# A change to a kernel

A Trainium2 kernel in raw Bass. Each change is traced through the code before it is run; then its result is given, and at the end why.

## The inputs

From the reference program:

~~~python
kernel_name = 'mk_vit_tower_d1_tok_img768_r4_e8acd8'
~~~

The reference program's inputs, by name, type and shape:

~~~text
x: float32 [64, 3, 224, 224]
L0_tok_freq_weight_h: float32 [16]
L0_tok_freq_weight_w: float32 [9]
L0_tok_proj_w: float32 [192, 432]
L0_tok_proj_b: float32 [192]
L0_tok_cls_token: float32 [1, 1, 192]
L0_tok_position_embeddings: float32 [1, 197, 192]
L0_attn_A_re: float32 [192, 64]
L0_attn_A_im: float32 [192, 64]
L0_attn_B_mat: float32 [192, 64]
L0_attn_C_mat: float32 [192, 64]
L0_attn_delta: float32 [192]
L0_ffn_router_w: float32 [192, 8]
L0_ffn_w_gate: float32 [8, 192, 192]
L0_ffn_w_up: float32 [8, 192, 192]
L0_ffn_w_down: float32 [8, 192, 192]
L0_ffn_ws_gate: float32 [192, 768]
L0_ffn_ws_up: float32 [192, 768]
L0_ffn_ws_down: float32 [768, 192]
L0_ffn_sg_w: float32 [192, 1]
L0_ffn_sg_b: float32 [1]
~~~

## The kernel

This version passes the check below. Parts that the changes do not touch are left out, as marked.

~~~python
from contextlib import ExitStack
import numpy as np
import concourse.bass as bass
from concourse import mybir
F32 = mybir.dt.float32
F16 = mybir.dt.float16
U32 = mybir.dt.uint32
ALU = mybir.AluOpType
ACT = mybir.ActivationFunctionType
B, C, IMG, P = 64, 3, 224, 16
SIDE = IMG // P
NPATCH = SIDE * SIDE
HALF = NPATCH // 2
SEQ = NPATCH + 1
D = 192
# ... lines 16 to 19 left out
NST = 64
E, HE, HS = 8, 192, 768
# ... lines 22 to 34 left out
CG = 8
NCG = D // CG
TC = NPATCH
DQ = DH // 2
SKIP = KL - SEQ
RW = SKIP + 1 + HALF + TC
AREA = max(12 * GT, NPATCH * DQ)
NEARLY = AREA // (CG * TC)
NTOK = B * SEQ
BT, NT = 512, 4
LAST_NT = 3
NBLK = NTOK // BT + 1
# ... lines 47 to 50 left out
XW = 2 * D
RX = XW + 8
W_SHARED = 4 * HS + NSH * D
W_EXPERT = 4 * HE + 2 * D
W_COLS = W_SHARED + E * W_EXPERT
UNIT = BT
# ... lines 57 to 59 left out
XROWS = FILL + NFILL * UNIT
OUT_ROWS = NTOK + UNIT
NTILE = (NBLK - 1) * NT + LAST_NT
HELD = NPATCH * DQ // D
OWN = 8
# ... lines 65 to 73 stand in the diff
STRAIGHT = MIN_UNITS - 2
def pixel_fold():
    pairs, selfs = [], []
# ... lines 77 to 86 left out
def dft_constants():
    first, _, npairs, rest = pixel_fold()
# ... lines 89 to 139 left out
    at, step = n * CG * RW, (2 * RW, CG // 2)
# ... lines 141 to 144 left out
def embed(nc, io, u, area, taps, pairs, resid, mixed, consts, early_in, row_out, yc, spare, weights):
    with ExitStack() as ctx:
        def sb(name, shape, dt=F32):
            return ctx.enter_context(nc.sbuf_tensor(name, shape, dt))
        def sem(name):
            return ctx.enter_context(nc.semaphore(name))
# ... lines 151 to 177 left out
        parts = ((0, ready, slice(0, ready * CG // 2)), (ready, NCG, slice(128 - (NCG - ready) * CG // 2, 128)))
# ... lines 179 to 184 left out
        add = sb("add", [HALF, 2, D])
# ... lines 186 to 209 left out
        block = ctx.enter_context(nc.Block())
        @block.sync
        def _(sp):
# ... lines 213 to 272 left out
        def _(act):
# ... lines 274 to 362 left out
        def _(pool):
            def rstd(g):
                i = g % NH
                pool.wait_ge(s["ve_ready"], g + 1)
                if g >= NH:
                    pool.wait_ge(s["u_ready"], g - NH + 1)
                nc.gpsimd.tensor_tensor(rs[i][:], ve[i][:], mhalf[:], ALU.pow).then_inc(s["rs_ready"], 1)
                pool.wait_ge(s["rs_ready"], g + 1)
                nc.gpsimd.tensor_tensor(nb[i][:], nm[i][:], rs[i][:], ALU.mult).then_inc(s["nb_ready"], 1)
            nc.gpsimd.memset(zero[:], 0.0).then_inc(s["pool_ready"], 1)
            nc.gpsimd.memset(mhalf[:], -0.5).then_inc(s["pool_ready"], 1)
            pool.wait_ge(s["pool_ready"], 2)
            pool.wait_ge(s["cmv_ready"], 1)
            nc.gpsimd.tensor_scalar(cve[:], cmv[:, 1:2], EPS, None, ALU.add).then_inc(s["cve_ready"], 1)
            pool.wait_ge(s["cve_ready"], 1)
            nc.gpsimd.tensor_tensor(crs[:], cve[:], mhalf[0:3, 0], ALU.pow).then_inc(s["cve_ready"], 1)
            def pair(part):
                at = parts[part][2]
                pool.wait_ge(s["sp_in"], 16 * (5 + part))
                pool.wait_ge(s["es_ready"], NG // QG)
                nc.gpsimd.tensor_copy(paired[at].rearrange("p t w -> p w t"), raw[at]).then_inc(s["pool_ready"], 1)
            for g in range(NG):
                rstd(g)
                if g in (KG + NK - 2, NG - 2):
                    pool.wait_ge(s["nb_ready"], g + 1)
                    pair(int(g == NG - 2))
                    pool.wait_ge(s["pool_ready"], 3 + int(g == NG - 2))
        @block.tensor
        def _(pe):
# ... lines 392 to 401 left out
            def tap_products(g, m):
                half, n = divmod((g - KG) * GI + m, NCG // 2)
                part = slice(half * NST, (half + 1) * NST)
# ... lines 405 to 446 left out
        def _(dve):
            n = [0]
            def step(ins):
                n[0] += 1
                ins.then_inc(s["vector_done"], 1)
                dve.wait_ge(s["vector_done"], n[0])
# ... lines 453 to 549 left out
            def finish(g):
                i = g % NH
                if g >= NH and by_act(g) < GI:
                    dve.wait_ge(s[f"h_out{i}"], 32 * (g // NH))
                    dve.wait_ge(s["u_ready"], g - NH + 1)
                for m in range(GI - by_act(g)):
                    dve.wait_ge(s["tokens_ready"], GI * g + m + 1)
                    nc.vector.scalar_tensor_tensor(
                        out=h[i][:, m].rearrange("p k d -> p (k d)"), in0=ps[0:HALF, GI * (g % 2) + m, 0:2 * D],
                        scalar=1.0 / SCALE, in1=add[:].rearrange("p k d -> p (k d)"),
                        op0=ALU.mult, op1=ALU.add).then_inc(s["h_dve"], 1)
                for name, count in all_evictions(g):
                    if count:
                        dve.wait_ge(s[name], count)
                if g >= 1:
                    dve.wait_ge(s["mv_ready"], g)
                for n in range(2 * GI):
                    last = nc.vector.bn_stats(st[:, n], h[i][:, n // 2, n % 2])
                last.then_inc(s["stats_ready"], 1)
                dve.wait_ge(s["stats_ready"], g + 1)
                if g >= NH:
                    dve.wait_ge(s["nb_ready"], g - NH + 1)
                for n in range(2 * GI):
                    last = nc.vector.bn_aggr(mv[i][:, n], st[:, n])
                last.then_inc(s["mv_ready"], 1)
                dve.wait_ge(s["mv_ready"], g + 1)
                nc.vector.tensor_scalar(nm[i][:], mv[i][:, :, 0:1], -1.0, None, ALU.mult)
                nc.vector.tensor_scalar(ve[i][:], mv[i][:, :, 1:2], EPS, None, ALU.add).then_inc(s["ve_ready"], 1)
# ... lines 578 to 634 left out
def mix(nc, u, area, y_stored, pairs, mixed, early_in, row_out, spare, block_stored, io, weights):
    with ExitStack() as ctx:
        def sb(name, shape, dt=F32):
            return ctx.enter_context(nc.sbuf_tensor(name, shape, dt))
        def sem(name):
            return ctx.enter_context(nc.semaphore(name))
# ... lines 641 to 649 left out
        block = ctx.enter_context(nc.Block())
# ... lines 651 to 653 left out
        def _(sp):
            def load(n):
                if n < HG:
                    load_toeplitz(sp, pairs, early[n % NEARLY], n, early_in[n % NEARLY])
                else:
                    load_toeplitz(sp, pairs, t[n % NTAP], n, t_in[n % NTAP])
            for n in range(HG, HG + NTAP):
                load(n)
            for n in range(NEARLY, HG):
                sp.wait_ge(conv1, n - NEARLY + 1)
                load(n)
            for n in range(HG + NTAP, NCG):
                sp.wait_ge(conv1, n - NTAP + 1)
                load(n)
            for n in range(2):
                load_weights(sp, io, weights, n)
            sp.wait_ge(row_out, 16 * 4)
        @block.tensor
        def _(pe):
            for n in range(NCG):
                if n < HG:
                    tile = early[n % NEARLY]
                    pe.wait_ge(early_in[n % NEARLY], 32 * (n // NEARLY + 1))
                else:
                    tile = t[n % NTAP]
                    pe.wait_ge(t_in[n % NTAP], 32 * ((n - HG) // NTAP + 1))
                for bank, (done, used) in enumerate(((conv0, y0), (conv1, y1))):
                    if n >= 2:
                        pe.wait_ge(used, n - 1)
                    for c in range(2 * bank, 2 * bank + 2):
                        col = (c % 2) * TC
                        for q in range(2):
                            o = ps[q * B:(q + 1) * B, 2 * (n % 2) + bank, col:col + TC]
                            nc.tensor.matmul(o, u[0:HALF + 1, 0, :, channel(n, q, c)], tile[:, q, c // 2, ::-1, c % 2],
                                             start=True, stop=False)
                        for q in range(2):
                            o = ps[q * B:(q + 1) * B, 2 * (n % 2) + bank, col + HALF:col + TC]
                            last = nc.tensor.matmul(o, u[0:HALF, 1, :, channel(n, q, c)],
                                                    tile[0:HALF, q, c // 2, ::-1, c % 2][:, 0:HALF],
                                                    start=False, stop=True)
                    last.then_inc(done, 1)
# ... lines 695 to 700 left out
        def _(act):
            for n in range(NCG):
                if n == HG:
                    act.wait_ge(y0, HG)
                    act.wait_ge(y1, HG)
                    store_mixed(act, y[0], mixed, 0, block_stored, 0, FIRST_IMAGES)
                act.wait_ge(conv0, n + 1)
                nc.scalar.mul(out_view(n, 0), sums(n, 0), 1.0 / SCALE).then_inc(y0, 1)
            act.wait_ge(y0, NCG)
            act.wait_ge(y1, NCG)
            store_mixed(act, y[1], mixed, 1, block_stored, 0, BLOCK_IMAGES)
            store_mixed(act, y[1], mixed, 1, y_stored, BLOCK_IMAGES, FIRST_IMAGES)
        @block.vector
        def _(dve):
            for n in range(NCG):
                dve.wait_ge(conv1, n + 1)
                nc.vector.tensor_scalar(out_view(n, 1), sums(n, 1), 1.0 / SCALE, None, ALU.mult).then_inc(y1, 1)
# ... lines 718 to 720 left out
def load_weights(queue, io, weights, n):
    at, width = weight_pieces()[n]
    queue.dma_start(weights["stage"][n % 2][:, 0:width], io["w_all"][:, at:at + width]).then_inc(weights["in"][n % 2], 16)
def load_constants(nc, io, ctx):
    def sb(name, shape, dt=F32):
        return ctx.enter_context(nc.sbuf_tensor(name, shape, dt))
    k = {"w_r": sb("wrf", [128, 2, E + 1]),
# ... lines 728 to 733 left out
         "in": ctx.enter_context(nc.semaphore("const_in"))}
    return k
def feed_forward(nc, io, spare, area, block_stored, y_stored, weights, resid, mixed, routed, parts, out, consts):
    with ExitStack() as ctx:
        t = {"w": [ctx.enter_context(nc.sbuf_tensor(f"ffn_w_{n}", [128, W_COLS], F16)) for n in ("hi", "lo")],
             "ident": consts["ident"],
             "units": ctx.enter_context(nc.sbuf_tensor("units", [128, 2, NU], U32)),
             "expert": ctx.enter_context(nc.sbuf_tensor("expert", [128, NU], F32)),
             "pairs": ctx.enter_context(nc.sbuf_tensor("pairs", [128, 1], U32)),
             "xt": [ctx.enter_context(nc.sbuf_tensor(f"xt{i}", [128, 3, BT], F16)) for i in range(XR)],
# ... lines 744 to 752 stand in the diff
    w = t["w"]
    wa = [x[:, 0:2 * HS].rearrange("p (k h) -> p k h", k=2) for x in w]
    wb = [x[:, 2 * HS:4 * HS].rearrange("p (k h) -> p k h", k=2) for x in w]
    wd = [x[:, 4 * HS:W_SHARED].rearrange("p (m d) -> p m d", m=NSH) for x in w]
    return wa, wb, wd
def sums_of(t, b, nt):
    n = b * NT
# ... lines 760 to 771 stand in the diff
        wr = [sb(f"wr_{n}", [128, 2, E + 1], F16) for n in ("hi", "lo")]
        wrf, tri, ids, ctab = (consts[n] for n in ("w_r", "tri", "ids", "ctab"))
        ones = sb("ones", [128, 128], F16)
        fields, _ = table_fields()
        def const(name, shape="p n -> p n", **kw):
# ... lines 777 to 789 left out
        NR = 3
# ... lines 791 to 801 left out
        words = [x[:, :, XW // 2:RX // 2] for x in rows_w]
# ... lines 803 to 813 left out
        carry = sb("carry", [128, 1])
# ... lines 815 to 823 left out
        units = sb("units_of", [128, E])
# ... lines 825 to 830 left out
        rowf = sb("rowf", [128, NU])
        colf = sb("colf", [128, NU])
        pairs2 = sb("pairs2", [128, NU // 2])
        pairf = sb("pairf", [128, 1])
        sg = [sb(f"sg{i}", [128, BT]) for i in range(2)]
        hf = [sb(f"hf{i}", [128, BT]) for i in range(2)]
        hh = [sb(f"hh{i}", [128, BT], F16) for i in range(2)]
        hl = [sb(f"hl{i}", [128, BT], F16) for i in range(2)]
        psg = ctx.enter_context(nc.psum_tensor("psg", [128, 2, 512], F32))
        psu = ctx.enter_context(nc.psum_tensor("psu", [128, 2, 512], F32))
# ... lines 841 to 854 stand in the diff
        def schedule(body):
            at = 0
            for p, n in enumerate(PACE):
                body(p, at, n)
                at += n
            assert at == NSH * NOW
        def turn(p):
            return 2 if p and PACE[p - 1] == 4 else 1
# ... lines 863 to 870 stand in the diff
                    sp.dma_start(yin[q][:, 0:nt, c * DQ:(c + 1) * DQ],
                                 rows(mixed[c], b, nt)).then_inc(s[f"rows_in{q}"], 16)
            def stage_in(n):
                if n >= 2:
                    sp.wait_ge(s["stage_lo"], n - 1)
                load_weights(sp, io, weights, n)
            sp.wait_ge(block_stored, 64)
# ... lines 878 to 880 left out
            sp.wait_ge(y_stored, 32)
# ... lines 882 to 887 left out
            for b in range(NBLK - 2):
                sp.wait_ge(s["h2_ready"], b + 1)
                if (b + 3) * BT > FIRST_IMAGES * SEQ:
                    sp.wait_ge(s["spare_out"], 32)
                    sp.wait_ge(s["area_out"], 64)
# ... lines 893 to 899 left out
            sp.wait_ge(s["fill_ready"], 1)
            for n in range(NFILL):
                sp.dma_start(routed[FILL + n * UNIT:FILL + (n + 1) * UNIT].rearrange("(t p) d -> p t d", p=128),
                             fill).then_inc(s["fillers"], 16)
            sp.dma_start(out[NTOK:OUT_ROWS].rearrange("(t p) d -> p t d", p=128),
                         fill[:, :, 0:XW // 2].bitcast(F32)).then_inc(s["fillers"], 16)
            sp.wait_ge(s["base_ready"], 1)
            for e in range(E):
                at = nc.sync.value_load(base_u[0:1, e:e + 1], min_val=e * CAP, max_val=e * CAP + NTOK)
# ... lines 909 to 916 stand in the diff
                    if c == 2 and b:
                        pe.wait_ge(s["ranks_read"], b)
                    for t in range(nt):
                        o = px16[c // 2][:, (c % 2) * BT + t * 128:(c % 2) * BT + (t + 1) * 128]
                        last = nc.tensor.transpose(o, xs[b % NR][:, t, c * 128:(c + 1) * 128], ident[:])
# ... lines 922 to 933 left out
            def ranks(b):
                pe.wait_ge(s["oh_ready"], b + 1)
# ... lines 936 to 953 left out
            def down(c):
# ... lines 955 to 966 left out
                last.then_inc(s["down"], 1)
            pe.wait_ge(consts["in"], 96)
            pe.wait_ge(s["wr_ready"], 1)
# ... lines 970 to 972 left out
            pe.wait_ge(s["stage_lo"], 3)
            def body(p, at, n):
                for i in range(n):
# ... lines 976 to 979 left out
                    if c == 2:
                        pe.wait_ge(s["stage_lo"], 4)
                    if c >= 2:
                        down(c - 2)
                    if i == 2 and p + 1 < NBLK:
                        transposes(p + 1, tiles(p + 1))
                    if i == 3 and p + 1 < NBLK:
                        router(p + 1, tiles(p + 1))
# ... lines 988 to 995 stand in the diff
            nc.scalar.copy(wr[0][:], wrf[:]).then_inc(s["wrf_hi"], 1)
            def normal(b, nt):
# ... lines 998 to 1003 left out
            def x_high(b, nt):
                act.wait_ge(s["xn_ready"], b + 1)
                if b >= NR:
                    act.wait_ge(s["xt_ps"], 2 * (b - NR) + 2)
                    act.wait_ge(s[f"sent{b % NR}"], SENT * (b // NR))
                nc.scalar.copy(xs[b % NR][:, 0:nt, 0:D], xn[:, 0:nt]).then_inc(s["xhi_ready"], 1)
            def x_out(b, nt):
# ... lines 1011 to 1018 left out
                nc.scalar.copy(xt[b % XR][:, 2, 0:nt * 128], px16[1][:, 0:nt * 128]).then_inc(s["xt_a"], 1)
# ... lines 1020 to 1032 left out
            def stage_high(n):
                at, width = pieces[n]
                act.wait_ge(staged[n % 2], 16 * (n // 2 + 1))
                nc.scalar.mul(w[0][:, at:at + width], stage[n % 2][:, 0:width], SCALE).then_inc(s["stage_hi"], 1)
# ... lines 1037 to 1042 left out
            def body(p, at, n):
                r = p + 1
                for i in range(n):
# ... lines 1046 to 1049 left out
                    if i == 0 and r < NBLK:
                        normal(r, tiles(r))
                        x_high(r, tiles(r))
                    if i == 1:
                        tanh(p, tiles(p))
                    if i == 2 and r < NBLK:
                        x_out(r, tiles(r))
                    if i == 3 and staged_at(p):
# ... lines 1058 to 1065 stand in the diff
            nc.gpsimd.memset(oh[:], 0.0).then_inc(s["memsets"], 1)
            pool.wait_ge(s["memsets"], 4)
            def rstd(b, nt):
# ... lines 1069 to 1083 left out
            def send(b, t):
                q = b % NR
                if t == 0:
                    pool.wait_ge(s["slots_ready"], b + 1)
                    if b:
                        pool.wait_ge(s["carried"], b)
                    nc.gpsimd.tensor_tensor(carry[:], eps[:, 0], eps[:, 0], ALU.add).then_inc(s["carried"], 1)
                for k in range(2):
                    nc.gpsimd.indirect_dma_start(
                        out=routed[:, :], out_offset=bass.IndirectOffsetOnAxis(ap=slot[q][:, k, t:t + 1], axis=0),
                        in_=rows_w[q][:, t, :], in_offset=None, bounds_check=XROWS - 1,
                        oob_is_err=False).then_inc(s[f"sent{q}"], 16)
# ... lines 1096 to 1099 left out
            def body(p, at, n):
                a = p + 2
                if p == NBLK - 1:
                    pool.wait_ge(s["stage_lo"], len(pieces))
                    nc.gpsimd.memset(fill.bitcast(F32), 0.0).then_inc(s["fill_clear"], 1)
                send(p, 0)
                send(p, 1)
                if a < NBLK:
                    rstd(a, tiles(a))
                send(p, 2)
                if a < NBLK:
                    x_low(a, tiles(a))
# ... lines 1112 to 1122 stand in the diff
            nc.vector.tensor_tensor(wr[1][:], wrf[:], wr[0][:], ALU.subtract).then_inc(s["wr_ready"], 1)
            def add(b, q, nt):
                dve.wait_ge(s[f"rows_in{q}"], 40 * (b - q) + 80)
                if b * NT >= OWN:
                    early = b * NT < OWN + SPARE
                    dve.wait_ge(s["spare_out" if early else "area_out"], 32 if early else 64)
# ... lines 1129 to 1143 left out
            def step(ins, b, k):
                ins.then_inc(s["route"], 1)
                dve.wait_ge(s["route"], ROUTE * b + k)
# ... lines 1147 to 1167 left out
                    nc.vector.tensor_tensor(oh[:, 0:NT], hot[:, 0], hot[:, 1], ALU.add).then_inc(s["oh_ready"], 1)
                else:
                    nc.vector.tensor_tensor(both[:], hot[:, 0], hot[:, 1], ALU.add).then_inc(s["last_block"], 1)
                    dve.wait_ge(s["last_block"], 1)
                    mask = valid[:, 1].unsqueeze(2).to_broadcast([128, NT, E])
                    nc.vector.tensor_tensor(oh[:, 0:NT], both[:], mask, ALU.mult).then_inc(s["oh_ready"], 1)
# ... lines 1174 to 1204 left out
                    nc.vector.tensor_tensor(slotf[:, :, 0:nt], slotf[:, :, 0:nt], away, ALU.add).then_inc(s["last_block"], 1)
# ... lines 1206 to 1208 left out
                nc.vector.tensor_copy(slot[q][:, :, 0:nt], slotf[:, :, 0:nt]).then_inc(s["slots_ready"], 1)
            def unit_table():
                k = [1]
                def step(ins):
                    k[0] += 1
                    ins.then_inc(s["table"], 1)
                    dve.wait_ge(s["table"], k[0])
                X = mybir.AxisListType.X
                nc.vector.tensor_copy(base_u[:], base[:]).then_inc(s["base_ready"], 1)
# ... lines 1218 to 1232 left out
                step(nc.vector.tensor_reduce(rowf[:], gj[:], op=ALU.add, axis=X))
                step(nc.vector.tensor_scalar(t["expert"][:], t["expert"][:], 1.0, None, ALU.subtract))
                nc.vector.scalar_tensor_tensor(out=rowf[:], in0=const("unit"), scalar=float(UNIT), in1=rowf[:],
# ... lines 1236 to 1248 stand in the diff
                dve.wait_ge(s["u_ps"], c + 1)
                if c >= 2:
                    dve.wait_ge(s["hl_ready"], c - 1)
                nc.vector.scalar_tensor_tensor(out=hf[i][:], in0=psu[:, i], scalar=1.0 / SCALE, in1=sg[i][:],
                                               op0=ALU.mult, op1=ALU.mult).then_inc(s["hf_ready"], 1)
            def low(c):
                dve.wait_ge(s["hh_ready"], c + 1)
                nc.vector.tensor_tensor(hl[c % 2][:], hf[c % 2][:], hh[c % 2][:],
                                        ALU.subtract).then_inc(s["hl_ready"], 1)
            def token_out(b):
                dve.wait_ge(s["down"], NSH * (b + 1))
                for i in range(NT):
# ... lines 1261 to 1264 left out
                    if i % 2:
                        last.then_inc(s["out_ready"], 1)
            nc.vector.tensor_copy(base[:], const("cap")).then_inc(s["table"], 1)
            dve.wait_ge(s["table"], 1)
            def stage_low(n):
                at, width = pieces[n]
                dve.wait_ge(s["stage_hi"], n + 1)
# ... lines 1272 to 1281 left out
            def body(p, at, n):
                r = p + 1
                for i in range(n):
# ... lines 1285 to 1302 left out
                    if i == 3 and r == NBLK:
                        dve.wait_ge(s["fill_clear"], 1)
                        nc.vector.tensor_copy(fill[:, :, XW // 2:XW // 2 + 1],
                                              ids[:, NBLK * NT:(NBLK + 1) * NT].unsqueeze(2)
                                              ).then_inc(s["fill_ready"], 1)
                        unit_table()
# ... lines 1309 to 1350 stand in the diff
            for i in range(STRAIGHT):
                body(i, i % 2)
            with eng.Fori(STRAIGHT // 2, n) as j:
                for i in range(2):
                    body(2 * j + i, i)
        def table(eng, row, i):
            lo, hi = ((0, XROWS - UNIT), (W_SHARED, W_SHARED + (E - 1) * W_EXPERT))[row]
            return eng.value_load(t["units"][0:1, row, bass.ds(i, 1)], min_val=lo, max_val=hi)
# ... lines 1359 to 1367 stand in the diff
                at = table(nc.sync, 0, i)
                sp.dma_start(xu[q][:], routed[bass.ds(at, UNIT)].rearrange("(t p) d -> p t d", p=128)
# ... lines 1370 to 1379 stand in the diff
                wait(pe, "xt_a", i)
                for c in range(3):
                    for k in range(NT):
                        o = px16[c // 2][:, (c % 2) * UNIT + k * 128:(c % 2) * UNIT + (k + 1) * 128]
                        last = nc.tensor.transpose(o, x16[q][:, k, c * 128:(c + 1) * 128], ident[:])
                    if c:
                        last.then_inc(s["xt_ps"], 1)
            def up(i, q):
# ... lines 1388 to 1392 left out
                pe.wait_ge(s["begun"], 1)
                for k, (ps, done) in enumerate(((psg, "g_ps"), (psu, "u_ps"), (psc, "c_ps"))):
# ... lines 1395 to 1399 left out
                    last.then_inc(s[done], 1)
            def down(i, q):
                col = table(nc.tensor, 1, i)
                wait(pe, "y_d", i)
                wait(pe, "y_a", i)
                pe.wait_ge(s["h0l_ready"], i + 1)
                pe.wait_ge(s["h1l_ready"], i + 1)
                pe.wait_ge(s["begun"], 1)
                prods = ((h0h, 0, 4 * HE), (h0h, 1, 4 * HE), (h0l, 0, 4 * HE), (h1s, 0, 4 * HE + D),
                         (h1s, 1, 4 * HE + D))
                for k in range(NT):
                    o = pso[:, k // 2, (k % 2) * D:(k % 2 + 1) * D]
                    for m, (h, part, off) in enumerate(prods):
                        last = nc.tensor.matmul(o, h[q][:, k * 128:(k + 1) * 128],
                                                w[part][:, bass.ds(col + off, D)],
# ... lines 1415 to 1420 stand in the diff
                if not (isinstance(i, int) and i == 0):
# ... lines 1422 to 1430 stand in the diff
                nc.scalar.copy(xt[q][:, 2], px16[1][:, 0:UNIT]).then_inc(s["xt_a"], 1)
            def y_out(i, q):
                act.wait_ge(s["down"], i + 1)
                wait(act, f"sent{q}", 32 * (i - q))
# ... lines 1435 to 1437 left out
                last.then_inc(s["y_a"], 1)
            x_out(0, 0)
            def body(i, q):
# ... lines 1441 to 1447 left out
                wait(act, "down", i - 1)
                nc.scalar.copy(h0h[q][:], h0[q][:]).then_inc(s["h0h_ready"], 1)
                x_out(i + 1, 1 - q)
                act.wait_ge(s["h1_ready"], i + 1)
                nc.scalar.copy(h1s[q][S], h1[q][S]).then_inc(s["h1h_ready"], 1)
                if not (isinstance(i, int) and i == 0):
# ... lines 1454 to 1462 stand in the diff
                pool.wait_ge(s["y_d"], i + 1)
                wait(pool, "turn", i)
                nc.gpsimd.tensor_tensor(carry[:], const[:], const[:], ALU.add).then_inc(s["turn"], 1)
                for k in range(NT):
                    nc.gpsimd.indirect_dma_start(
                        out=parts[:, :], out_offset=bass.IndirectOffsetOnAxis(ap=token[q][:, k:k + 1], axis=0),
                        in_=y[q][:, k, :], in_offset=None, bounds_check=2 * NTOK - 1,
                        oob_is_err=False).then_inc(s[f"sent{q}"], 16)
            nc.gpsimd.memset(const[:], 0.0).then_inc(s["const_ready"], 1)
            nc.gpsimd.memset(span[:], float(NTOK)).then_inc(s["const_ready"], 1)
            pool.wait_ge(s["const_ready"], 2)
            def body(i, q):
                if not (isinstance(i, int) and i == 0):
# ... lines 1476 to 1486 stand in the diff
                nc.vector.tensor_copy(words[:, bass.ds(i * NT, NT)], xu[q][:, :, XW // 2:RX // 2]
                                      ).then_inc(s["words_ready"], 1)
            def meta(i, q):
                dve.wait_ge(s["words_ready"], i + 1)
                word = words[:, bass.ds(i * NT, NT)]
# ... lines 1492 to 1500 left out
                wait(dve, f"sent{q}", 32 * (i - q))
                wait(dve, "y_a", i - 1)
# ... lines 1503 to 1509 left out
            def y_out(i, q):
# ... lines 1511 to 1516 left out
                last.then_inc(s["y_d"], 1)
            dve.sem_inc(s["begun"], 1)
            dve.wait_ge(s["const_ready"], 2)
# ... lines 1520 to 1535 left out
                if not (isinstance(i, int) and i == 0):
                    meta(i - 1, 1 - q)
                    y_out(i - 1, 1 - q)
# ... lines 1539 to 1575 stand in the diff
                if b == NBLK - 1:
                    old = (NBLK - 1) * BT - LAST_START
                    sp.dma_start(out[LAST_START + old:LAST_START + 128], sums[old:128, 0]).then_inc(stored, 16)
                    lo, sums = 1, sums[:, 1:]
                    n[0] += 1
                rows = out[start(b) + lo * 128:start(b) + tiles(b) * 128].rearrange("(t p) d -> p t d", p=128)
                sp.dma_start(rows, sums).then_inc(stored, 16)
                n[0] += 1
            for b in range(NBLK):
                if b >= RING:
                    store(b - RING)
                nt = tiles(b)
                for k in range(2):
                    at = k * NTOK + start(b)
                    sp.dma_start(y[b % RING][:, k, 0:nt], parts[at:at + nt * 128].rearrange("(t p) d -> p t d", p=128)
                                 ).then_inc(y_in[b % RING], 16)
# ... lines 1592 to 1599 stand in the diff
                    pe.wait_ge(hf_ready, c - 1)
                for k, (ps, done) in enumerate(((psg, g_ps), (psu, u_ps))):
                    cols = slice(m * 128, (m + 1) * 128)
                    prods = ((wa[0], 0), (wa[1], 0), (wa[0], 2), (wb[0], 1), (wb[1], 1))
                    for a, (wt, x) in enumerate(prods):
                        last = nc.tensor.matmul(ps[:, c % 2, 0:nt * 128], wt[:, k, cols],
                                                xt[b % XR][:, x, 0:nt * 128], start=(a == 0), stop=(a == 4))
                    last.then_inc(done, 1)
# ... lines 1608 to 1613 stand in the diff
                    o = pso[:, k // 2, (k % 2) * D:(k % 2 + 1) * D]
                    prods = ((hh, 0), (hh, 1), (hl, 0))
                    for a, (hx, i) in enumerate(prods):
# ... lines 1617 to 1619 left out
                last.then_inc(down_ps, 1)
            for c in range(CHUNKS + 2):
                if c < CHUNKS:
# ... lines 1623 to 1630 stand in the diff
                    act.wait_ge(g_ps, c + 1)
                    if c >= 2:
                        act.wait_ge(hf_ready, c - 1)
                    nc.scalar.activation(sg[c % 2][:, 0:n], psg[:, c % 2, 0:n], ACT.Silu,
                                         scale=1.0 / SCALE).then_inc(sg_ready, 1)
                if c >= 1:
                    n = place(c - 1)[2] * 128
                    act.wait_ge(hf_ready, c)
# ... lines 1639 to 1653 stand in the diff
                dve.wait_ge(u_ps, c + 1)
                if c >= 2:
                    dve.wait_ge(hl_ready, c - 1)
                nc.vector.scalar_tensor_tensor(out=hf[i][:, 0:n], in0=psu[:, i, 0:n], scalar=1.0 / SCALE,
                                               in1=sg[i][:, 0:n], op0=ALU.mult, op1=ALU.mult).then_inc(hf_ready, 1)
            def low(c):
                i, n = c % 2, place(c)[2] * 128
                dve.wait_ge(hh_ready, c + 1)
                nc.vector.tensor_tensor(hl[i][:, 0:n], hf[i][:, 0:n], hh[i][:, 0:n],
                                        ALU.subtract).then_inc(hl_ready, 1)
            def token_out(b):
                dve.wait_ge(down_ps, NSH * (b - NOW + 1))
                for i in range(tiles(b)):
# ... lines 1667 to 1670 left out
                    if i % 2 or i == tiles(b) - 1:
                        last.then_inc(out_ready, 1)
            def combine(b):
                i = b % RING
                dve.wait_ge(pair_added, b + 1)
                if b >= NOW:
                    dve.wait_ge(out_ready, 2 * (b - NOW + 1))
                sums = sums_of(t, b, tiles(b))
                nc.vector.tensor_tensor(sums, sums, y[i][:, 0, 0:tiles(b)], ALU.add).then_inc(all_added, 1)
            done = 0
            for c in range(CHUNKS):
                hidden(c)
                if c:
# ... lines 1684 to 1696 stand in the diff
    resid = nc.dram_tensor("resid", (NTOK, D), F32, kind="Internal").ap()
    mixed = nc.dram_tensor("mixed", (4, NTOK, DQ), F32, kind="Internal").ap()
    routed = nc.dram_tensor("routed", (XROWS, RX // 2), U32, kind="Internal").ap()
    parts = nc.dram_tensor("parts", (2 * NTOK, D), F32, kind="Internal").ap()
    with ExitStack() as outer:
        y_stored = outer.enter_context(nc.semaphore("y_stored"))
        area = outer.enter_context(nc.sbuf_tensor("area", [128, AREA], F32))
        spare = outer.enter_context(nc.sbuf_tensor("spare", [128, NPATCH * DQ], F32))
        consts = load_constants(nc, io, outer)
        weights = {"stage": [outer.enter_context(nc.sbuf_tensor(f"stage{i}", [128, W_EXPERT], F32)) for i in range(2)],
                   "in": [outer.enter_context(nc.semaphore(f"stage_in{i}")) for i in range(2)]}
        block_stored = outer.enter_context(nc.semaphore("block_stored"))
        row_out = outer.enter_context(nc.semaphore("row_out"))
        early_in = [outer.enter_context(nc.semaphore(f"early_in{i}")) for i in range(NEARLY)]
# ... lines 1711 to 1751 left out
def layout(inputs):
    g = {k.replace("L0_", ""): np.asarray(v) for k, v in inputs.items()}
    first, second, _, rest = pixel_fold()
# ... lines 1755 to 1792 left out
def kernel(**inputs):
# ... lines 1794 to 1797 left out
    arrays, io = {}, {}
    for name, a in layout(inputs).items():
        arrays[f"in_{name}_dram"] = a
        io[name] = nc.dram_tensor(f"in_{name}_dram", a.shape, _mybir.dt.from_np(a.dtype), kind="ExternalInput").ap()
# ... lines 1802 to 1805 left out
~~~

## The check

Each version is built for the chip and then run in the instruction-level simulator with its race detector on. The run must end, and the outputs must be finite and agree with the reference within bounds. A version can fail by a data race, a semaphore race, a deadlock, NaN or inf, wrong values, a read of memory that it has not written, or a refusal by the build. The simulator fills memory that was never written with NaN and refuses most reads of bytes that still belong to an earlier tile.

## Change 1, to the kernel above

~~~diff
--- before.py
+++ after.py
@@ -65,9 +65,9 @@
 SPARE = HELD // NT * NT
 NOWHERE = 1 << 22
 NU = 60
-NLATE = 5
+NLATE = 6
 NOW = NBLK - NLATE
-PACE = [5, 5, 4] * ((NBLK - 1) // 3) + [8]
+PACE = [5, 4, 5, 4, 4] * 4 + [5, 4, 5, 4] + [8]
 XR = 8
 MAX_UNITS = 2 * NTOK // UNIT + E
 MIN_UNITS = -(-2 * NTOK // UNIT)
@@ -744,9 +744,37 @@
              "alpha": [ctx.enter_context(nc.sbuf_tensor(f"alpha{i}", [128, NT], F32)) for i in range(XR)],
              "sums": [ctx.enter_context(nc.sbuf_tensor("sums", [128, OWN, D], F32))[:]]
              + [x[:, 0:HELD * D].rearrange("p (t d) -> p t d", d=D) for x in (spare, area)]}
-        shared_expert(nc, io, t, spare, area, block_stored, y_stored, weights, resid, mixed, routed, out, consts)
-        routed_experts(nc, t, weights, routed, parts)
-        finish(nc, t, weights, parts, out)
+        sems = {name: ctx.enter_context(nc.semaphore(name)) for name in
+                ("units_ready", "ranks_read", "out_ready", "sent0", "sent1", "sent2", "r_sent0", "r_sent1", "r_y_a", "r_y_d")}
+        shared = shared_expert(nc, io, ctx, sems, t, spare, area, block_stored, y_stored, weights, resid, mixed, routed, out, consts)
+        experts = routed_experts(nc, ctx, sems, t, weights, routed, parts)
+        end = finish(nc, ctx, sems, t, weights, parts, out)
+        block = ctx.enter_context(nc.Block())
+        @block.sync
+        def _(sp):
+            shared["sync"](sp)
+            n = experts["sync"](sp)
+            end["sync"](sp, n)
+        @block.tensor
+        def _(pe):
+            shared["tensor"](pe)
+            n = experts["tensor"](pe)
+            end["tensor"](pe, n)
+        @block.scalar
+        def _(act):
+            shared["scalar"](act)
+            experts["scalar"](act)
+            end["scalar"](act)
+        @block.gpsimd
+        def _(pool):
+            shared["gpsimd"](pool)
+            experts["gpsimd"](pool)
+            end["gpsimd"](pool)
+        @block.vector
+        def _(dve):
+            shared["vector"](dve)
+            experts["vector"](dve)
+            end["vector"](dve)
 def tiles(b):
     return NT if b < NBLK - 1 else LAST_NT if b == NBLK - 1 else 0
 def shared_weights(t):
@@ -760,12 +788,12 @@
     part = 0 if n < OWN else 1 if n < OWN + SPARE else 2
     at = n - (0, OWN, OWN + SPARE)[part]
     return t["sums"][part][:, at:at + nt]
-def shared_expert(nc, io, t, spare, area, block_stored, y_stored, weights, resid, mixed, routed, out, consts):
+def shared_expert(nc, io, outer, sems, t, spare, area, block_stored, y_stored, weights, resid, mixed, routed, out, consts):
     with ExitStack() as ctx:
         def sb(name, shape, dt=F32):
             return ctx.enter_context(nc.sbuf_tensor(name, shape, dt))
         def sem(name):
-            return ctx.enter_context(nc.semaphore(name))
+            return outer.enter_context(nc.semaphore(name))
         w, ident = t["w"], t["ident"]
         wa, wb, wd = shared_weights(t)
         xt, alpha = t["xt"], t["alpha"]
@@ -841,14 +869,14 @@
         psx = ctx.enter_context(nc.psum_tensor("psx", [128, 2, 512], F32))
         pso = ctx.enter_context(nc.psum_tensor("pso", [128, 2, 512], F32))
         px16 = [psx[:, i].bitcast(F16) for i in range(2)]
-        names = ("spare_out", "area_out", "oh_ready", "rank_ps", "ranks_read", "slots_ready", "last_block",
-                 "sent0", "sent1", "sent2", "carried", "table", "fill_clear", "fill_ready", "base_ready", "fillers", "stage_hi", "stage_lo", "wrf_hi", "wr_ready", "memsets",
+        names = ("spare_out", "area_out", "oh_ready", "rank_ps", "slots_ready", "last_block",
+                 "carried", "table", "fill_clear", "fill_ready", "base_ready", "fillers", "stage_hi", "stage_lo", "wrf_hi", "wr_ready", "memsets",
                  "rows_in0", "rows_in1", "h2_ready", "stats_ready", "mv_ready", "nm_ready", "ve_ready", "rs_ready", "nb_ready", "xn_ready",
                  "xhi_ready", "xlo_ready", "xt_ps", "xt_0", "xt_a", "lg_ps", "lg_ready", "route", "th_ready",
                  "g_ps", "u_ps", "sg_ready", "hf_ready",
-                 "hh_ready", "hl_ready", "down", "out_ready")
+                 "hh_ready", "hl_ready", "down")
         s = {name: sem("b_" + name) for name in names}
-        block = ctx.enter_context(nc.Block())
+        s.update((name, sems[name]) for name in ("units_ready", "ranks_read", "out_ready", "sent0", "sent1", "sent2"))
         ROUTE = 10
         SENT = 32 * NT
         SHIFT = LAST_START
@@ -863,8 +891,7 @@
         def rows(dram, b, nt):
             at = b * BT if nt == NT else SHIFT
             return dram[bass.ds(at, nt * 128)].rearrange("(t p) d -> p t d", p=128)
-        @block.sync
-        def _(sp):
+        def sync(sp):
             def load(b, q, nt):
                 sp.dma_start(hin[q][:, 0:nt], rows(resid, b, nt)).then_inc(s[f"rows_in{q}"], 16)
                 for c in range(4):
@@ -909,8 +936,10 @@
                 sp.dma_start(routed[bass.ds(at, UNIT)].rearrange("(t p) d -> p t d", p=128),
                              fill).then_inc(s["fillers"], 16)
             sp.wait_ge(s["fillers"], 16 * (NFILL + 1 + E))
-        @block.tensor
-        def _(pe):
+            sp.wait_ge(s["carried"], NBLK)
+            for q in range(NR):
+                sp.wait_ge(s[f"sent{q}"], 32 * sum(tiles(b) for b in range(q, NBLK, NR)))
+        def tensor(pe):
             def transposes(b, nt):
                 pe.wait_ge(s["xlo_ready"], b + 1)
                 for c in range(3):
@@ -988,8 +1017,7 @@
             schedule(body)
             for c in (NSH * NOW - 2, NSH * NOW - 1):
                 down(c)
-        @block.scalar
-        def _(act):
+        def scalar(act):
             act.wait_ge(consts["in"], 96)
             nc.scalar.mul(wrf[:], wrf[:], SCALE).then_inc(s["wrf_hi"], 1)
             act.wait_ge(s["wrf_hi"], 1)
@@ -1058,8 +1086,7 @@
                         stage_high(staged_at(p))
             schedule(body)
             high(NSH * NOW - 1)
-        @block.gpsimd
-        def _(pool):
+        def gpsimd(pool):
             nc.gpsimd.memset(mhalf[:], -0.5).then_inc(s["memsets"], 1)
             nc.gpsimd.memset(eps[:], EPS).then_inc(s["memsets"], 1)
             nc.gpsimd.memset(ones[:], 1.0).then_inc(s["memsets"], 1)
@@ -1112,11 +1139,7 @@
                 if tiles(p) == NT:
                     send(p, 3)
             schedule(body)
-            for q in range(NR):
-                tiles_sent = sum(tiles(b) for b in range(q, NBLK, NR))
-                pool.wait_ge(s[f"sent{q}"], 32 * tiles_sent)
-        @block.vector
-        def _(dve):
+        def vector(dve):
             dve.wait_ge(s["memsets"], 4)
             dve.wait_ge(consts["in"], 96)
             dve.wait_ge(s["wrf_hi"], 2)
@@ -1236,13 +1259,13 @@
                                                op0=ALU.mult, op1=ALU.add)
                 step(nc.vector.tensor_scalar(colf[:], t["expert"][:], float(E - 1), None, ALU.min))
                 step(nc.vector.tensor_scalar(colf[:], colf[:], float(W_EXPERT), float(W_SHARED), ALU.mult, ALU.add))
-                nc.vector.tensor_copy(t["units"][:, 0], rowf[:])
-                nc.vector.tensor_copy(t["units"][:, 1], colf[:])
+                nc.vector.tensor_copy(t["units"][:, 0], rowf[:]).then_inc(s["units_ready"], 1)
+                nc.vector.tensor_copy(t["units"][:, 1], colf[:]).then_inc(s["units_ready"], 1)
                 step(nc.vector.tensor_tensor(pairs2[:], start[:, E:E + 1].to_broadcast([128, NU // 2]),
                                              const("even"), ALU.is_gt))
                 step(nc.vector.tensor_reduce(pairf[:], pairs2[:], op=ALU.add, axis=X))
                 step(nc.vector.tensor_scalar(pairf[:], pairf[:], 1.0, None, ALU.subtract))
-                step(nc.vector.tensor_copy(t["pairs"][:], pairf[:]))
+                nc.vector.tensor_copy(t["pairs"][:], pairf[:]).then_inc(s["units_ready"], 1)
             def hidden(c):
                 i = c % 2
                 dve.wait_ge(s["sg_ready"], c + 1)
@@ -1309,42 +1332,45 @@
             schedule(body)
             low(NSH * NOW - 1)
             token_out(NOW - 1)
-def routed_experts(nc, t, weights, routed, parts):
+        return {"sync": sync, "tensor": tensor, "scalar": scalar, "gpsimd": gpsimd, "vector": vector}
+def routed_experts(nc, outer, sems, t, weights, routed, parts):
     with ExitStack() as ctx:
         def sb(name, shape, dt=F32):
             return ctx.enter_context(nc.sbuf_tensor("unit_" + name, shape, dt))
         w, ident = t["w"], t["ident"]
         H1 = HE - 128
-        xu = [sb(f"xu{i}", [128, NT, RX // 2], U32) for i in range(2)]
-        x16 = [x[:].bitcast(F16) for x in xu]
-        xt = [sb(f"xtu{i}", [128, 3, UNIT], F16) for i in range(2)]
-        token = [sb(f"token{i}", [128, NT], U32) for i in range(2)]
-        words = sb("words", [128, NU * NT, 4], U32)
+        const = sb("const", [128, 1])
+        carry = sb("carry", [128, 1])
         gates = [sb(f"gates{i}", [128, NT]) for i in range(2)]
         span = sb("span", [128, NT])
         shift = sb("shift", [128, NT])
         gate1 = sb("gate_part", [128, NT])
+        token = [sb(f"token{i}", [128, NT], U32) for i in range(2)]
+        xu = [sb(f"xu{i}", [128, NT, RX // 2], U32) for i in range(2)]
+        x16 = [x[:].bitcast(F16) for x in xu]
+        xt = [sb(f"xtu{i}", [128, 3, UNIT], F16) for i in range(2)]
+        words = sb("words", [128, NU * NT, 4], U32)
         sg0, sg1 = (weights["stage"][0][:, i * UNIT:(i + 1) * UNIT] for i in range(2))
         h0 = [sb(f"h0_{i}", [128, UNIT]) for i in range(2)]
         h1 = [sb(f"h1_{i}", [128, UNIT]) for i in range(2)]
         h0h = [sb(f"h0h{i}", [128, UNIT], F16) for i in range(2)]
         h0l = [sb(f"h0l{i}", [128, UNIT], F16) for i in range(2)]
         h1s = [sb(f"h1s{i}", [128, UNIT], F16) for i in range(2)]
-        const = sb("const", [128, 1])
-        carry = sb("carry", [128, 1])
         y = [sb(f"yu{i}", [128, NT, D]) for i in range(2)]
         psg = ctx.enter_context(nc.psum_tensor("u_gate", [128, 512], F32))
         psu = ctx.enter_context(nc.psum_tensor("u_up", [128, 512], F32))
         psc = ctx.enter_context(nc.psum_tensor("u_short", [128, 512], F32))
+        ctx.enter_context(nc.psum_tensor("u_unused", [128, 512], F32))
         psx = ctx.enter_context(nc.psum_tensor("u_turn", [128, 2, 512], F32))
         pso = ctx.enter_context(nc.psum_tensor("u_out", [128, 2, 512], F32))
         px16 = [psx[:, i].bitcast(F16) for i in range(2)]
         names = ("x_in0", "x_in1", "xt_ps", "xt_d", "xt_a", "words_ready", "parts_ready", "meta", "g_ps", "u_ps", "c_ps", "sg0_ready",
                  "sg1_ready", "h0_ready", "h1_ready", "h0h_ready", "h0l_ready", "h1h_ready", "h1l_ready", "down",
-                 "y_a", "y_d", "sent0", "sent1", "turn", "begun", "const_ready")
-        s = {name: ctx.enter_context(nc.semaphore("r_" + name)) for name in names}
-        block = ctx.enter_context(nc.Block())
-        def pairs(eng):
+                 "turn", "begun", "const_ready")
+        s = {name: outer.enter_context(nc.semaphore("r_" + name)) for name in names}
+        s.update((name, sems["r_" + name]) for name in ("sent0", "sent1", "y_a", "y_d"))
+        def pairs(eng, queue):
+            queue.wait_ge(sems["units_ready"], 3)
             return eng.value_load(t["pairs"][0:1, 0:1], min_val=MIN_UNITS // 2 - 1,
                                   max_val=(MAX_UNITS + 1) // 2 - 1) + 1
         def schedule(n, eng, body):
@@ -1359,9 +1385,8 @@
         def wait(eng, name, value):
             if not (isinstance(value, int) and value <= 0):
                 eng.wait_ge(s[name], value)
-        @block.sync
-        def _(sp):
-            n = pairs(nc.sync)
+        def sync(sp):
+            n = pairs(nc.sync, sp)
             def load(i, q):
                 wait(sp, "xt_ps", 2 * (i - 1))
                 wait(sp, "words_ready", i - 1)
@@ -1370,10 +1395,11 @@
                              ).then_inc(s[f"x_in{q}"], 16)
             schedule(n, sp, load)
             load(2 * n, 0)
-        @block.tensor
-        def _(pe):
-            n = pairs(nc.tensor)
+            return n
+        def tensor(pe):
+            n = pairs(nc.tensor, pe)
             pe.wait_ge(s["begun"], 1)
+            pe.wait_ge(sems["ranks_read"], NBLK)
             def transposes(i, q):
                 pe.wait_ge(s[f"x_in{q}"], 8 * (i - q) + 16)
                 wait(pe, "xt_d", i)
@@ -1415,6 +1441,7 @@
                                                 start=(m == 0 and k % 2 == 0), stop=(m == 4), skip_group_check=True)
                 last.then_inc(s["down"], 1)
             transposes(0, 0)
+            pe.wait_ge(sems["out_ready"], 2 * NOW)
             def body(i, q):
                 up(i, q)
                 transposes(i + 1, 1 - q)
@@ -1422,9 +1449,9 @@
                     down(i - 1, 1 - q)
             schedule(n, pe, body)
             down(2 * n - 1, 1)
-        @block.scalar
-        def _(act):
-            n = pairs(nc.scalar)
+            return n
+        def scalar(act):
+            n = pairs(nc.scalar, act)
             S = slice(128 - H1, 128)
             def x_out(i, q):
                 act.wait_ge(s["xt_ps"], 2 * i + 2)
@@ -1454,9 +1481,8 @@
                     y_out(i - 1, 1 - q)
             schedule(n, act, body)
             y_out(2 * n - 1, 1)
-        @block.gpsimd
-        def _(pool):
-            n = pairs(nc.gpsimd)
+        def gpsimd(pool):
+            n = pairs(nc.gpsimd, pool)
             def send(i, q):
                 pool.wait_ge(s["meta"], i + 1)
                 pool.wait_ge(s["y_a"], i + 1)
@@ -1476,11 +1502,8 @@
                     send(i - 1, 1 - q)
             schedule(n, pool, body)
             send(2 * n - 1, 1)
-            for q in range(2):
-                pool.wait_ge(s[f"sent{q}"], 64 * n)
-        @block.vector
-        def _(dve):
-            n = pairs(nc.vector)
+        def vector(dve):
+            n = pairs(nc.vector, dve)
             S = slice(128 - H1, 128)
             def keep_words(i, q):
                 dve.wait_ge(s[f"x_in{q}"], 8 * (i - q) + 16)
@@ -1539,37 +1562,42 @@
             schedule(n, dve, body)
             meta(2 * n - 1, 1)
             y_out(2 * n - 1, 1)
-def finish(nc, t, weights, parts, out):
+        return {"sync": sync, "tensor": tensor, "scalar": scalar, "gpsimd": gpsimd, "vector": vector}
+def finish(nc, outer, sems, t, weights, parts, out):
     with ExitStack() as ctx:
         def sb(name, shape, dt=F32):
             return ctx.enter_context(nc.sbuf_tensor("end_" + name, shape, dt))
         def sem(name):
-            return ctx.enter_context(nc.semaphore("e_" + name))
+            return outer.enter_context(nc.semaphore("e_" + name))
         RING = 5
         wa, wb, wd = shared_weights(t)
         xt, alpha = t["xt"], t["alpha"]
-        y = [sb(f"part{i}", [128, 2, NT, D]) for i in range(RING)]
+        y = [sb(f"part{i}", [128, 2, NT, D]) for i in range(RING - 1)]
+        sb("gap", [128, 40])
         sg = [weights["stage"][0][:, i * BT:(i + 1) * BT] for i in range(2)]
         hf = [weights["stage"][1][:, i * BT:(i + 1) * BT] for i in range(2)]
         hh = [sb(f"hh{i}", [128, BT], F16) for i in range(2)]
         hl = [sb(f"hl{i}", [128, BT], F16) for i in range(2)]
+        y.append(sb(f"part{RING - 1}", [128, 2, NT, D]))
         psg = ctx.enter_context(nc.psum_tensor("end_gate", [128, 2, 512], F32))
         psu = ctx.enter_context(nc.psum_tensor("end_up", [128, 2, 512], F32))
+        ctx.enter_context(nc.psum_tensor("end_unused", [128, 2, 512], F32))
         pso = ctx.enter_context(nc.psum_tensor("end_out", [128, 2, 512], F32))
         y_in = [sem(f"y_in{i}") for i in range(RING)]
         pair_added, all_added, stored = sem("pair_added"), sem("all_added"), sem("stored")
         g_ps, u_ps, sg_ready, hf_ready, hh_ready, hl_ready, down_ps, out_ready = (
             sem(n) for n in ("g_ps", "u_ps", "sg_ready", "hf_ready", "hh_ready", "hl_ready", "down_ps", "out_ready"))
-        block = ctx.enter_context(nc.Block())
         CHUNKS = NSH * NLATE
+        FIRST_COMBINED = 6
         def place(c):
             j, m = divmod(c, NSH)
             return NOW + j, m, tiles(NOW + j)
         def start(b):
             return b * BT if b < NBLK - 1 else LAST_START
-        @block.sync
-        def _(sp):
+        def sync(sp, units):
             n = [0]
+            for q in range(2):
+                sp.wait_ge(sems[f"r_sent{q}"], 64 * units)
             def store(b):
                 sp.wait_ge(all_added, b + 1)
                 sums, lo = sums_of(t, b, tiles(b)), 0
@@ -1592,8 +1620,7 @@
             for b in range(NBLK - RING, NBLK):
                 store(b)
             sp.wait_ge(stored, 16 * n[0])
-        @block.tensor
-        def _(pe):
+        def tensor(pe, units):
             def up(c):
                 b, m, nt = place(c)
                 if c >= 2:
@@ -1608,6 +1635,9 @@
             def down(c):
                 b, m, nt = place(c)
                 pe.wait_ge(hl_ready, c + 1)
+                if c == 0:
+                    pe.wait_ge(sems["r_y_d"], 2 * units)
+                    pe.wait_ge(sems["r_y_a"], 2 * units)
                 for k in range(nt):
                     if m == 0 and k % 2 == 0 and c:
                         pe.wait_ge(out_ready, 2 * (b - NOW - 1) + k // 2 + 1)
@@ -1623,8 +1653,7 @@
                     up(c)
                 if c >= 2:
                     down(c - 2)
-        @block.scalar
-        def _(act):
+        def scalar(act):
             for c in range(CHUNKS + 1):
                 if c < CHUNKS:
                     n = place(c)[2] * 128
@@ -1639,15 +1668,13 @@
                     if c >= 3:
                         act.wait_ge(down_ps, c - 2)
                     nc.scalar.copy(hh[(c - 1) % 2][:, 0:n], hf[(c - 1) % 2][:, 0:n]).then_inc(hh_ready, 1)
-        @block.gpsimd
-        def _(pool):
+        def gpsimd(pool):
             for b in range(NBLK):
                 i, nt = b % RING, tiles(b)
                 pool.wait_ge(y_in[i], 32 * (b // RING + 1))
                 nc.gpsimd.tensor_tensor(y[i][:, 0, 0:nt], y[i][:, 0, 0:nt], y[i][:, 1, 0:nt],
                                         ALU.add).then_inc(pair_added, 1)
-        @block.vector
-        def _(dve):
+        def vector(dve):
             def hidden(c):
                 i, n = c % 2, place(c)[2] * 128
                 dve.wait_ge(sg_ready, c + 1)
@@ -1684,13 +1711,14 @@
                     low(c - 1)
                 if c % NSH == 1 and c > NSH:
                     token_out(NOW + c // NSH - 1)
-                elif c >= 2:
+                while done < (c + 1 - FIRST_COMBINED) * 4 // 5:
                     combine(done)
                     done += 1
             low(CHUNKS - 1)
             token_out(NBLK - 1)
             for b in range(done, NBLK):
                 combine(b)
+        return {"sync": sync, "tensor": tensor, "scalar": scalar, "gpsimd": gpsimd, "vector": vector}
 def build(nc, io, out):
     taps = nc.dram_tensor("taps", (D, RW), F32, kind="Internal").ap()
     pairs = nc.dram_tensor("tap_pairs", (D // 2, RW, 2), F32, kind="Internal").ap()
~~~

### Trace

1. Hunks in order.
 - Constants: `NLATE` 5 to 6, new `PACE`.
 - `feed_forward`: ten shared semaphores and one Block that runs three sets of closures.
 - `shared_expert`: semaphores come from `outer`. Its Block is gone and its `sent` waits move to SP, with a `carried` wait added. `units_ready` is added in the table.
 - `routed_experts`: SBUF order changed, `u_unused` added, waits on `units_ready`, `ranks_read` and `out_ready` added, final Pool waits removed.
 - `finish`: `gap`, `part4` moved last, `end_unused`, `r_sent` waits on SP, `r_y_d`/`r_y_a` on PE, and a new combine loop.

2. Counts. NTOK = 64*197 = 12608, so NBLK = 25. NSH = 6 and NOW = 19, so `schedule` must total 114. The new list gives 4*22 + 18 + 8 = 114, with 20 + 4 + 1 = 25 entries. The assert holds.

3. Does the slower pace overrun the `xt`/`alpha` rings of 8? At body p, block p+1 overwrites block p-7. ACT does `x_out` at i == 2. For p = 23 the body starts at chunk 102, so i = 2 is chunk 104, while block 16 ends at chunk 101. For p = 22 it is 97+2 = 99 against 95. PE issues `router(p+1)` at i == 3, chunk 105 for p = 23. The last down of block 16, `down(101)`, is issued at chunk 103, so gate values for block 24 arise later. Blocks 19 to 24 use slots 3,4,5,6,7,0, which are distinct.

4. `turn(p)` gives 2 after a pace of 4. The new list puts a 4-body after a 4-body, which the old one never did. The uses of `turn` are left out. Indices 2 and 3 exist in a 4-body, and the printed i == 3 actions still run. Nothing printed fails.

5. Removed Block between shared and routed, PSUM. Shared: psg 0-1, psu 2-3, psx 4-5, pso 6-7. Routed: 0, 1, 2, unused 3, psx 4-5, pso 6-7. `transposes(0, 0)` writes 4-5. Before it stand `begun` (DVE, after `token_out(18)`, which waits `down` >= 114) and `ranks_read` >= 25. The shared rule `if c == 2 and b: ... ranks_read, b` shows one increment per block, so 25 arrives and covers the last reader of that bank. `up(0)` and `down(0)` follow `out_ready` >= 38. Shared `token_out` gives two per block for 19 blocks, 38 exactly. `begun` comes from a sequencer increment and alone would not prove completion, but `out_ready` hangs on the reading instructions.

6. SBUF, shared to routed. Both stacks begin at one base, and shared begins with `wr_hi`, `wr_lo`, `ones`. Pool's early memsets touch only `const` and `span`. Packed they lie within bytes 0-56; with 32-byte rounding they lie within 0-160. Either falls in `wr`/`ones`. Could PE still read those? Pool has passed `slots_ready` >= 25 in `send(24, 0)`. Slots need the ranks, and these need router(24). Closed by that wait.

7. `xu[0]` is the first large overwrite. SP first waits `carried` >= 25, `fillers`, and `sent0..2`. For q = 0 there are 8*4+3 = 35 tiles, 1120; two DMAs of 16 per tile match. Hence no indirect DMA still reads `rows_w` or `slot`. `pairs` then waits `units_ready` 3, the last coming from the last table instruction, so table temporaries are free too. Chunks of shared still running use `sg`, `hf`, `hh`, `hl`, allocated after rings that already include three 3136-byte row buffers and the load buffers. Exact addresses are left out. `xu` ends near 6.5 KB. Routed writes above it, apart from DVE's first copy into `words`, follow PE work behind `begun`.

8. `units_ready`: three increments, all DVE, and every wait is for the total 3. DVE itself waits before its own `value_load`. The dropped `step` on pairs removes one `table` increment at the end only, with no later printed wait on it.

9. Deadlock across this joint? SP needs sends and fillers. Sends need `slots_ready` 25, fillers need DVE at p = 24, i = 3. PE reaches the routed `x_in0` wait only after all shared downs, so these producers are not behind it. DVE's `begun` precedes its wait for `const_ready`, and Pool reaches its memsets independently.

10. Routed to finish, PSUM. `up` writes 0-3. The preceding PE `down(2n-1, 1)` waited `h0l_ready` and `h1l_ready` at 2n, which follow the reads of gate, up and short sums. Bank 4-5 is left to the extra `x_out(2n)`. Is pso safe? At c == 0, `r_y_d` and `r_y_a` >= 2n cover both evacuators, one increment each per unit.

11. Routed to finish, SBUF, rounded to 32: const/carry/gates/span/shift/gate1/token end at 288, xu 6560, xt 12704, words 16544, h0 20640, h1 24736, h0h 26784, h0l 28832, h1s 30880, yu 37024. Finish: four parts to 24576, gap to 24736, hh to 26784, hl to 28832, part4 to 34976. So `hh` lies on `h0h` and `hl` on `h0l`. Their writers wait through `g_ps`/`u_ps` for finish matmuls issued after the last routed down; matmuls complete in program order. Packed, `hl` would touch `h1s`, also read by those downs.

12. Parts overlay xu, xt, words, h0, h1, h1s, yu. SP waits `r_sent` 64n each: n units per parity, four DMAs, 16 each. A send needs `meta`, `y_a`, `y_d`. The surplus unit 2n is the suspicious one: ACT `x_out(2n)` writes `xt` with no later consumer. In ACT's program it precedes `y_out(2n-1)`; ScalarE is strict FIFO and `y_a` 2n rides on an instruction behind it. DVE's corresponding copies precede its last `y_d`. Thus DMA into parts follows them.

13. Stage buffers: finish `sg` reuses routed sg0/sg1 in stage 0, whose readers came before `h0l`/`h1l`. `hf` uses stage 1; `fill` was retired by `fillers`.

14. Combine loop: CHUNKS = 36. At c = 5 and 6 the target is 0, at c = 7 it is 1, at c = 35 it is 24. combine(19) occurs at c = 30, token_out(19) at c = 7. combine(23) occurs at c = 35, token_out(23) at 31. Block 24 comes after the loop. Could SP's ring cycle with it? Loading b = 5 needs all_added 1, from combine(0), whose data is loaded unconditionally. No cycle.

15. Sums of b < 19: `token_out` writes precede `out_ready` 38, then PE, then DVE's waits on PE, then combine. Ordered.

16. Semaphores: 10 + 43 + 23 + 16 = 92, plus outer ones, below the 256 on the core, of which some are reserved; prefixes keep names apart. SBUF growth is 160 bytes in a phase of about 35 KB, under the routed 37 KB.

17. Forecast: no fault follows from the printed lines. The riskiest new access is SP's load into `xu[0]` over shared's buffers, closed by SP's `carried` wait and `units_ready`. Residual doubt lies in the hidden uses of `turn` and the hidden shared addresses.

Verdict before the run: it passes the check (chance of passing: 74 in 100).

### Result

The version failed with a data race.

~~~text
RaceCondition: Single-core race (core 0)
WRITE(end_part0) without proper synchronization with prior op READ(unit_const) which is Pool instruction #654, but this WRITE is only synchronized with Pool instructions through #649. The current op is SDMA packets on HWDGE queue of SP (qSPDynamicHW) engines 0,1,2,3,4,5,6,7,8,9,10,11,12,13,14,15 (#384 on engine 0).
Prior Instruction I-20098 :  PL TensorTensor wait:S[r_turn]>=R[Pool_tmp_20095] out=[dt.float32@unit_carry_set:[[1, 128], [1, 1]]] in=[dt.float32@unit_const_set:[[1, 128], [1, 1]], dt.float32@unit_const_set:[[1, 128], [1, 1]]] op=AluOpType.add  update:S[r_turn]++1
Current Instruction I-4148 :  SP DMACopy wait:S[r_sent1]>=R[SP_tmp_4144] out=[dt.float32@end_part0_set:[[1536, 128], [192, 4], [1, 192]]] in=[dt.float32@parts_set:[[192, 128], [24576, 4], [1, 192]]] queue=qSPDynamicHW mode=Copy oob_is_err=True cce_op=AluOpType.bypass single_packet=False ant_dge_precooked=True  update:S[e_y_in0]+=16
~~~

## Trying a fix

The message says that SP's copy into `end_part0` is not ordered after Pool's #654, which reads `unit_const`, adds to `r_turn` and writes `unit_carry`; it is ordered only through #649. In `send`, Pool waits for `turn` to reach i, issues that add, then four indirect DMAs. Their completions count `sent`, so they prove the add of the preceding unit, five instructions back, but not their own, which Pool had not waited for when it issued them. The last `send(2 * n - 1, 1)` leaves one add uncovered. The change removed the Block between the phases and moved `const` and `carry` to the front, under `part0`. SP must also see `turn` at 2n. A wait there adds no stall to each send and mirrors the existing `carried` wait.

~~~diff
--- before.py
+++ after.py
@@ -746,5 +746,5 @@
              + [x[:, 0:HELD * D].rearrange("p (t d) -> p t d", d=D) for x in (spare, area)]}
         sems = {name: ctx.enter_context(nc.semaphore(name)) for name in
-                ("units_ready", "ranks_read", "out_ready", "sent0", "sent1", "sent2", "r_sent0", "r_sent1", "r_y_a", "r_y_d")}
+                ("units_ready", "ranks_read", "out_ready", "sent0", "sent1", "sent2", "r_sent0", "r_sent1", "r_y_a", "r_y_d", "r_turn")}
         shared = shared_expert(nc, io, ctx, sems, t, spare, area, block_stored, y_stored, weights, resid, mixed, routed, out, consts)
         experts = routed_experts(nc, ctx, sems, t, weights, routed, parts)
@@ -1367,7 +1367,7 @@
         names = ("x_in0", "x_in1", "xt_ps", "xt_d", "xt_a", "words_ready", "parts_ready", "meta", "g_ps", "u_ps", "c_ps", "sg0_ready",
                  "sg1_ready", "h0_ready", "h1_ready", "h0h_ready", "h0l_ready", "h1h_ready", "h1l_ready", "down",
-                 "turn", "begun", "const_ready")
+                 "begun", "const_ready")
         s = {name: outer.enter_context(nc.semaphore("r_" + name)) for name in names}
-        s.update((name, sems["r_" + name]) for name in ("sent0", "sent1", "y_a", "y_d"))
+        s.update((name, sems["r_" + name]) for name in ("sent0", "sent1", "y_a", "y_d", "turn"))
         def pairs(eng, queue):
             queue.wait_ge(sems["units_ready"], 3)
@@ -1597,4 +1597,5 @@
         def sync(sp, units):
             n = [0]
+            sp.wait_ge(sems["r_turn"], 2 * units)
             for q in range(2):
                 sp.wait_ge(sems[f"r_sent{q}"], 64 * units)
~~~

Each of the 2n sends adds one to `turn`, so the wait for 2n is exact, can be met, and covers the last add before SP writes any part. Pool's sends need nothing from SP's finish code, so no cycle arises. The semaphore only moves to the shared dictionary, and the total stays the same. Readers on DVE, ACT and PE are already behind the last sends. Left-out lines may still hide another overlap at the removed boundaries. Chance of passing: 82 in 100.

The patched version passed the check.

The run confirms the cause: with SP waiting for `r_turn` at `2 * units`, the race is gone and the check passes, though the patched version was not run on a chip. The patch cures the fault. It gives up only SP's freedom to load the first part before the last add has finished.

## Why change 1 failed

A DMA's completion count does not prove an earlier Pool compute instruction done unless a wait or an explicit drain on Pool had shown that instruction done before the DMA was issued. The rule comes from the message. The Trainium skill's GPSIMD reference agrees that consecutive Pool instructions are no barrier between Q7 cores. Before the change, the end of the routed Block kept the reuse apart.

On a chip, a late `carry` write could damage `part0`, but the add would have to outlast later DMAs, so harm is unclear (not run).

The trace in hindsight. The forecast was wrong, and step 12 is where it failed.
It says "Parts overlay xu, xt, words, h0, h1, h1s, yu", leaving out the small buffers that step 11 had just placed at the start, "const/carry/gates/span/shift/gate1/token end at 288".
Step 12 also gave a send's waits as `meta`, `y_a` and `y_d`, and counted its four DMAs, but passed over the Pool add and its `turn` increment. It was assumed that full `r_sent` counts finish everything in the send.

Counting `turn` would have shown the gap: 2n increments, the highest wait 2n-1, and none on SP.
The change itself prints the matching case in the shared phase, `sp.wait_ge(s["carried"], NBLK)` beside the `sent` waits. Step 7 used that line without asking for its counterpart in `finish`, which the patched version supplies.
The recounted bytes of step 11, the combine counts of step 14 and the 92 semaphores of step 16 stand.

To carry over. When a phase's closing Block is removed and its SBUF is reused, list every buffer in the reused range, the small ones too, and check that each engine's last compute instruction touching each is proved done by a wait, on its own increment or on one that is ordered after its completion, or, for reuse by that same engine, by an explicit drain. A completion count from DMAs issued after a Pool compute instruction, with no wait or explicit drain in between that covers that instruction, does not prove it done.
